# A change to a kernel

A Trainium2 kernel in raw Bass. Each change is traced through the code before it is run; then its result is given, and at the end why.

## The inputs

From the reference program:

~~~python
kernel_name = 'mk_early_fusion_embed_d1_tok_img1024_r4_af8871'
~~~

The reference program's inputs, by name, type and shape:

~~~text
x: float32 [32, 96, 96, 3]
x_txt: int32 [32, 32]
L0_tok_W_proj: float32 [256, 768]
L0_tok_b_proj: float32 [256]
L0_tok_pos_emb: float32 [36, 256]
L0_txt_weights: float32 [1026, 256]
L0_attn_W_x: float32 [512, 256]
L0_attn_b_x: float32 [512]
L0_attn_W_g: float32 [512, 256]
L0_attn_b_g: float32 [512]
L0_attn_conv_w: float32 [512, 1, 3]
L0_attn_conv_b: float32 [512]
L0_attn_A_raw: float32 [512, 16]
L0_attn_B_ssm: float32 [512, 16]
L0_attn_C_ssm: float32 [512, 16]
L0_attn_W_dt: float32 [512, 256]
L0_attn_b_dt: float32 [512]
L0_attn_W_out: float32 [256, 512]
L0_attn_b_out: float32 [256]
L0_attn_ln_g: float32 [256]
L0_attn_ln_b: float32 [256]
L0_ffn_router_w: float32 [4, 256]
L0_ffn_rn_g: float32 [256]
L0_ffn_rn_b: float32 [256]
L0_ffn_w1: float32 [4, 256, 512]
L0_ffn_ln_g: float32 [4, 512]
L0_ffn_ln_b: float32 [4, 512]
L0_ffn_w2: float32 [4, 512, 256]
L0_ffn_on_g: float32 [256]
L0_ffn_on_b: float32 [256]
~~~

## The kernel

This version passes the check below. Parts that the changes do not touch are left out, as marked.

~~~python
from contextlib import ExitStack
import concourse.bass as bass
from concourse import mybir
F32 = mybir.dt.float32
F32R = mybir.dt.float32r
I32 = mybir.dt.int32
U32 = mybir.dt.uint32
ALU = mybir.AluOpType
ACT = mybir.ActivationFunctionType
AX = mybir.AxisListType.X
P = 128
def build_kernel(nc, ins, out):
    B, IMG, _, CH = ins["x"].shape
    LT = ins["x_txt"].shape[1]
    D, PD = ins["L0_tok_W_proj"].shape
    PS = 16
    HP = IMG // PS
    LI = HP * HP
    L = LI + LT
    H, S = ins["L0_attn_A_raw"].shape
    E, _, HF = ins["L0_ffn_w1"].shape
    N = L * B
    NT = N // P
    TPT = P // B
    PARTS = [range(0, 8), range(8, NT)]
    NTI = LI // TPT
    DC, HC = D // P, H // P
    EPS = 1e-5
    BLOCKS = [(n, min(512, N - n)) for n in range(0, N, 512)]
    NB = len(BLOCKS)
    GB = B // 2
    ROWS = GB * HP
    CK = PD // P
    KT = CK // 2
    PWC = PS * CH
    NH0 = NT - NTI
    QN, QH = 16, H // HC // 16
    QC = QH * HC
    NBLK = [(2 * P * len(t) + E * (P - 1)) // P for t in PARTS]
    FIRST = [0, NBLK[0]]
    STRIDE = [len(t) + 1 for t in PARTS]
    NONE = [E * n for n in STRIDE]
    NK = sum(NBLK)
    TAB = (max(NBLK) + 3) // 4 * 4
    DEEP = 8
    FILL = 11
    FILLS = sum((n + FILL) // FILL for n in NONE)
    DX = D + 2
    LR = (L + 15) // 16 * 16
    stack = ExitStack()
    with stack:
        def sb(name, shape, dt=F32):
            return stack.enter_context(nc.sbuf_tensor(name, shape, dt))
        sems = {}
        def sem(name):
            if name not in sems:
                sems[name] = stack.enter_context(nc.semaphore(name))
            return sems[name]
        ident = sb("ident", [P, P])
# ... lines 60 to 64 left out
        rowid = sb("rowid", [P, 1])
# ... lines 66 to 117 left out
        rsum = sb("rsum", [P, NT])
        mA = sb("mA", [2, 1])
        mB = sb("mB", [2, 1])
        slot = sb("slot", [P, NT, 2], U32)
        base = (nc.sbuf_base + 63) // 64 * 64
        def at(name, shape, offset, dt=F32):
            return nc.alloc_sbuf_tensor_at(name, shape, dt, offset=offset)
        def size(*shape):
            n = 4
            for s in shape:
                n *= s
            return (n + 63) // 64 * 64
        def place(start, end, *wanted):
            got = []
            for name, shape, *dt in wanted:
                got.append(at(name, shape, start, *dt))
                start += size(*shape[1:])
            assert start <= end, (wanted[-1][0], start, end)
            return got
        R1 = base
        R2 = R1 + 2 * size(DC, N)
        R3 = R2 + 6 * size(DC, H)
        R4 = R3 + size(5 * N + 4 * B)
        R5 = R4 + size(P, L) + 2 * size(P, B)
        R6 = R5 + 3 * size(L * QC)
        R7 = R6 + size(2, D) + size(D) + 64
        TOP = nc.sbuf_usable_end
        xT_hi, xT_lo = place(R1, R2, ("xT_hi", [P, DC, N], F32R), ("xT_lo", [P, DC, N], F32R))
        h1, x2s = place(R1, R3, ("h1", [P, NT, D]), ("x2s", [P, NT, DX]))
        y, U2 = place(R4, R5, ("y", [P, P, L]), ("U2", [L, 2, P, B]))
        (gb1,) = place(R4 + 3 * size(B, L), R4 + 4 * size(B, L), ("gb1", [P, N]))
        WT = place(R2, R3, *[(f"WT{w}_{v}", [P, DC, H], F32R) for w in ("dt", "x", "g") for v in ("hi", "lo")])
        WT = [WT[0:2], WT[2:4], WT[4:6]]
        AUX = R1 + size(NT, D) + size(NT, DX)
        assert AUX >= R2
        Wo, zjunk, rwt, w1_lo, w1_hi, w2, ong_b, onb_b, ysb, before, beats, ties, ranks, lastk, etab, rowr, toid, tally, sl0, sl1, sl = place(
            AUX, R4, ("Wo", [P, HC, D]), ("zjunk", [P, 2, D]), ("rwt", [E, D]), ("w1_lo", [P, E, DC, HF], F32R),
            ("w1_hi", [P, E, DC, HF], F32R), ("w2", [P, E, HC, D]), ("ong_b", [P, D]), ("onb_b", [P, D]), ("ysb", [P, 2, D]), ("before", [P, E, E]), ("beats", [P, 5, E, E]),
            ("ties", [P, 5, E, E]), ("ranks", [P, 5, E]), ("lastk", [P, 4, E]), ("etab", [1, 48], I32),
            ("rowr", [1, 48], I32), ("toid", [P, 8], U32), ("tally", [P, NT + 2, E]),
            ("sl0", [P, 5, E]), ("sl1", [P, 2, 5]), ("sl", [P, 2, 5, E]))
        RAW = AUX + size(HC, D) + size(2, D) + size(D)
        assert AUX + size(HC, D) + size(2, D) + size(D) <= R2 + 2 * size(DC, H) and RAW + size(E, DC, HF) <= R3
        w1raw = at("w1raw", [P, E, DC, HF], RAW)
        XI, pT_lo1, pT_hi, WpT_hi, WpT_lo, Wpr, Wr0, Wr1, Wr2 = place(
            R3, R5, ("XI", [ROWS, 2, HP, PD]), ("pT_lo1", [P, KT, LI, B], F32R), ("pT_hi", [P, CK, LI, B], F32R),
            ("WpT_hi", [P, CK, D], F32R), ("WpT_lo", [P, CK, D], F32R), ("Wpr", [P, DC, PD]), ("Wr0", [P, HC, D]),
            ("Wr1", [P, HC, D]), ("Wr2", [P, HC, D]))
        Wr = [Wr0, Wr1, Wr2]
        pT_lo = [at("pT_lo0", [P, 2 * DC, N], R1, F32R), pT_lo1]
        ur, hb, gb0 = place(R3, R4, ("ur", [P, 2, N + 2 * B]), ("hb", [P, 2, N]), ("gb0", [P, N]))
        gb = [gb0, gb1]
        posD, tabl, tabl_hi, tabl_lo = place(
            R2 + 4 * size(DC, H), R3, ("posD", [B, LT, B], F32R), ("tabl", [LT + 2, D]), ("tabl_hi", [LT + 2, D], F32R),
            ("tabl_lo", [LT + 2, D], F32R))
        spt, spj = place(R4, R5, ("spt", [P, 4, 512]), ("spj", [P, 2, 512]))
        yT, r1, h0r, xb, xg, bT_hi, bT_lo, hn = place(
            R4 + size(P, L), R5, ("yT", [P, 2, HC, P]),
            ("r1", [P, 4, D]), ("h0r", [P, 4, D]), ("xb", [P, 3, D]), ("xg", [P, 4, DX]), ("bT_hi", [P, 2, DC, P], F32R),
            ("bT_lo", [P, 2, DC, P], F32R), ("hn", [P, 2, HF]))
        got, acc = place(R4, R4 + size(P, L), ("got", [P, DEEP, 2, D]), ("acc", [P, DEEP, D]))
        OH, posb, posb_hi, posb_lo, sel, h0s, xs, tok, tf, zrow = place(
            R5, R6, ("OH", [LT + 2, LT * B], F32R), ("posb", [LI, D]), ("posb_hi", [LI, D], F32R), ("posb_lo", [LI, D], F32R),
            ("sel", [LI, LI, B], F32R), ("h0s", [P, NH0, D]), ("xs", [P, 2, D]), ("tok", [B, LT], I32), ("tf", [B, 8, LT]),
            ("zrow", [QN, (L - 1) * QC // 4]))
        bpb = at("bpb", [LI, D], R5 + size(LT * B) + 2 * size(D))
        (Eb,) = place(R5, R6, ("Eb", [P, HC, L, S]))
        Tb = (place(R5, R6, *[(f"Tb{i}", [LR, L, QC]) for i in range(3)])
              + place(R4 + 2 * size(B, L), R4 + 3 * size(B, L), ("Tb3", [LR, L, QC]))
              + place(R1, R2, *[(f"Tb{i}", [LR, L, QC]) for i in range(4, 8)]))
        TOEP = [0, 1, 2, 3, 0, 1, 2, 3, 0, 1, 2, 4, 5, 6, 7, 0]
        toep_use = lambda q: TOEP[:q].count(TOEP[q]) + 1
        (hr,) = place(R5, R6, ("hr", [P, 3, HC, P]))
        (bo_hl,) = place(AUX + size(HC, D) + size(2, D), R3, ("bo_hl", [2, D], F32R))
        (xT2,) = place(R6, R7, ("xT2", [P, DC, P]))
        (zpad,) = place(R6 + size(H), R7, ("zpad", [P, DX]))
        ones2, ebk = place(R6 + size(H), R7, ("ones2", [2, P], F32R), ("ebk", [P, NK]))
        (busy,) = place(R6, R7, ("busy", [P, 512], F32R))
        (Kk,) = place(R6, TOP, ("Kk", [P, HC, L]))
        (kt,) = place(R6, TOP, ("kt", [LR, QN, QC]))
        Wor = place(R6, TOP, ("Wor0", [P, H]), ("Wor1", [P, H]))
        vec_rows, araw, bcs, amat, atmp, adt, wmix, winv, kio = place(
            R7, TOP, ("vec_rows", [52, P]), ("araw", [P, HC, S]), ("bcs", [P, 2, HC, S]), ("amat", [P, HC, S]),
            ("atmp", [P, HC, S]), ("adt", [P, HC, S]), ("wmix", [P, HC, S]), ("winv", [P, HC, S]), ("kio", [P, L]))
        gsel, past, picked, part_gb, kth, rowf = place(
            R7, TOP, ("gsel", [P, NK, 2, HC]), ("past", [P, E - 1, TAB]), ("picked", [P, E - 1, TAB]),
            ("part_gb", [P, TAB, 2, HC]), ("kth", [P, TAB]), ("rowf", [1, 2, TAB]))
        bo = zjunk[0:2, 1, :]
        h0d = nc.dram_tensor("h0_spill", [NT, P, D], F32).ap()
        xsd = [nc.dram_tensor(f"sorted_x{p}", [(NONE[p] + 1) * P, DX], F32).ap() for p in range(2)]
        yd = nc.dram_tensor("expert_y", [2 * N + NK * P, D], F32).ap()
        kpd = nc.dram_tensor("ssm_kernels", [QN, LR + L - 1, QC], F32).ap()
        bank = [stack.enter_context(nc.psum_tensor(f"bank{i}", [P, 512], F32)) for i in range(8)]
        x = ins["x"]
        img = x.rearrange("(g b) (hp py) w c -> g (b hp) py (w c)", g=2, py=PS)
        w_dram = [ins[n].rearrange("(c p) d -> p c d", p=P) for n in ("L0_attn_W_dt", "L0_attn_W_x", "L0_attn_W_g")]
        def rows(name):
            a = ins[name]
            while len(a.shape) > 1:
                a = a.rearrange("a b -> (a b)")
            return a.rearrange("(r p) -> r p", p=P)
        def vecs(name):
            first = 0
            for n in VECS:
                count = rows(n).shape[0]
                if n == name:
                    return first, count
                first += count
        VECS = ["L0_attn_b_x", "L0_attn_b_g", "L0_attn_b_dt", "L0_attn_conv_b", "L0_ffn_rn_g", "L0_ffn_rn_b",
                "L0_ffn_ln_g", "L0_ffn_ln_b"]
        NV = sum(rows(n).shape[0] for n in VECS)
        bx0, bg0, bdt0, cb0, rng0, rnb0, lng0, lnb0 = (vecs(n)[0] for n in VECS)
        state = lambda n: ins[n].rearrange("(c p) s -> p c s", p=P)
        TILE_ORDER = list(range(NTI, NT)) + list(range(NTI))
        BLOCK_ORDER = [3, 4, 0, 1, 2]
        H0_OUT = [(0, NH0), (NH0, NH0 + 3), (NH0 + 3, NH0 + 6), (NH0 + 6, NT)]
        def ready_tiles(nb):
            t0, t1 = BLOCKS[nb][0] // P, (BLOCKS[nb][0] + BLOCKS[nb][1]) // P
            return 1 + max(TILE_ORDER.index(t) for t in range(t0, t1))
        PREP = [("pos", 0), ("pos", 1), ("vec",)] + [("wp", c) for c in range(0, CK, 2)]
        IMAGES = [("img", half, g, wp) for g in range(2) for wp in range(HP) for half in range(2)]
        WEIGHTS = [("w", w, dc) for w in range(3) for dc in range(DC)]
        A_RING = PREP + IMAGES + WEIGHTS
        LAST_IMAGES = (len(PREP) + len(IMAGES) - 2, len(PREP) + len(IMAGES) - 1)
        A_STEPS = [("ring", q) for q in range(len(PREP))]
        ahead = list(range(len(PREP), len(A_RING)))
        for k in range(NT + 3):
            A_STEPS += [(f"a{s + 1}", TILE_ORDER[k - s]) for s in (3, 2, 1, 0) if 0 <= k - s < NT]
            count = 3 if k < NH0 else 1
            A_STEPS += [("ring", q) for q in ahead[:count]]
            ahead = ahead[count:]
# ... lines 249 to 251 left out
        FB = [list(range(i, min(i + 2, NT))) for i in range(0, NT, 2)]
# ... lines 253 to 260 left out
        RG = [range(0, 4), range(4, 8), range(8, 12), range(12, NT)]
# ... lines 262 to 264 left out
        RUN = 0.1
        HEAD = PARTS[0].stop // 2
        STARTS = dict(tiles=((-228.34, 36.22), (-51.95, 71.10)), blocks=((49.05, 19.06), (417.37, 19.11)),
                      sums=((579.34, 113.82), (1443.32, 34.88)))
        BY_TILE = ["h0in", "yT", "xb", "h0b", "out", "x2T", "lgm", "gat", "fin"]
        BY_GROUP = ["lg", "sel", "rank"]
        BY_PART = ["table", "rel", "wts"]
        BLOCKWISE = ["load", "b1", "b2", "rs", "b3", "b4", "regs"]
        SUMS = ["gat", "fin", "c1w", "c1", "c1s", "c2"]
        AT = {
# ... lines 275 to 305 left out
        def order(who):
            steps = []
            for kind in AT[who]:
                count = NK if kind in BLOCKWISE else NT if kind in BY_TILE + ["scat"] else len(RG) if kind in BY_GROUP else E if kind == "w1s" else 2 if kind in BY_PART else len(FB)
                steps += [(kind, i) for i in range(count) if kind != "regs" or (i - FIRST[block_part(i)]) % 8 == 0]
            return sorted(steps, key=lambda s: place_of(who, *s))
        CONSTS_AT = 8
        AHEAD = 4
        SV = 2 * QN // HC
# ... lines 315 to 317 left out
        def woven(j, nbs):
            v0 = SV * (j - 2)
            return [s for nb in nbs for s in proj(j, [nb]) + ssm(v0 + min(2 * nb, SV), v0 + min(2 * nb + 2, SV))]
        LATE = 2 * SV
        C_STEPS = (proj(1, range(NB)) + turns(0) + [("kT",)] + proj(2, range(NB)) + ssm(0, 4) + turns(1)
# ... lines 323 to 326 left out
        C_RING = [s for s in C_STEPS if s[0] not in ("proj", "ssm")]
        quads = lambda a: a.rearrange("p (m q) -> p q m", q=HC)
        def reached(nb, lag):
            n0, w = BLOCKS[nb]
            return max(0, n0 - lag * B), (N if nb == NB - 1 else n0 + w - lag * B)
        def c_reader(q):
            kind = C_RING[q][0]
            turn = kind == "uT" and (C_RING[q][1] < HC - 1 or C_RING[q][2] % 2 == 0)
            return "act" if kind == "wo" or turn else "dve"
        def y_reader(v):
            return "dve" if v >= LATE and v % 2 else "act"
        def y_read(v):
            who = y_reader(v)
            return who, sum(y_reader(k) == who for k in range(v + 1))
        def c_read(q):
            who = c_reader(q)
            return who, sum(c_reader(k) == who for k in range(q + 1))
        def store(eng, i):
            if aside(i):
                eng.wait_ge(sem("result_pool"), sum(1 for t in range(i + 1) if aside(t)))
            else:
                eng.wait_ge(sem("result"), sum(1 for t in range(i + 1) if not aside(t)))
            eng.dma_start(out[:, TPT * i:TPT * (i + 1), :].rearrange("b t d -> t b d"), acc[:, i % DEEP, :]).then_inc(
                sem(f"out_stored{i % DEEP}"), 16)
        def h0_out(eng):
            for n in range(len(H0_OUT)):
                eng.wait_ge(sem(f"h0_stored{n}"), 32 if n == len(H0_OUT) - 1 else 16)
        def split3(pe, out_ap, a_hi, a_lo, b_hi, b_lo, start, stop):
            pe.matmul(out_ap, a_hi, b_hi, start=start, stop=False)
            pe.matmul(out_ap, a_hi, b_lo, start=False, stop=False)
            return pe.matmul(out_ap, a_lo, b_hi, start=False, stop=stop)
        def copy_b(act, o, i, bias):
            return act.activation(o, i, ACT.Identity, bias=bias)
        def log1p(act, q):
            w = BLOCKS[BLOCK_ORDER[q // HC]][1]
            act.wait_ge(sem("dt_exp"), q + 1)
            act.activation(spt[:, q % 4, 0:w], spt[:, q % 4, 0:w], ACT.Ln, bias=onec[:]).then_inc(sem("dt_ln"), 1)
        def patches(ps):
            return ps[:, 0:KT * ROWS].rearrange("p (k b hp) -> p k hp b", k=KT, hp=HP)
        def patches_hi(half, g, wp):
            return pT_hi[:].rearrange("p c (hp wp) b -> p c hp wp b", wp=HP)[
                :, half * KT:(half + 1) * KT, :, wp, g * GB:(g + 1) * GB]
        def lo_chunk(c):
            return pT_lo[0][:, c, 0:LI * B] if c < KT else pT_lo1[:, c - KT].rearrange("p t b -> p (t b)")
        def patches_lo(half, g, wp):
            a = pT_lo[0][:, 0:KT, 0:LI * B] if half == 0 else pT_lo1[:].rearrange("p c t b -> p c (t b)")
            return a.rearrange("p c (hp wp b) -> p c hp wp b", hp=HP, wp=HP)[:, :, :, wp, g * GB:(g + 1) * GB]
        def turned(eng, step, who):
            q = C_RING.index(step)
            if c_reader(q) != who:
                return
            _, j, k = step
            eng.wait_ge(sem("c_ps"), q + 1)
            if j >= 2:
                eng.wait_ge(sem("ssm_mm"), SV * (j - 1))
            dst = U2[:, j % 2, :, 4 * k:4 * k + 4]
            src = bank[4 + q % 2][0:L, :].rearrange("p (b h) -> p h b", b=4)
            ins_ = (eng.activation(dst, src, ACT.Identity) if who == "act" else eng.tensor_copy(dst, src))
            ins_.then_inc(sem(f"c_read_{who}"), 1)
        def spread(a, w):
            return a.rearrange("p (t o) -> p t o", o=1).broadcast_to([P, w, E])
        block = stack.enter_context(nc.Block())
        @block.sync
        def _(sp):
            sp.dma_start(tok[:], ins["x_txt"]).then_inc(sem("tok_in"), 16)
            at_row = 0
            for n in VECS:
                a = rows(n)
                sp.dma_start(vec_rows[at_row:at_row + a.shape[0], :], a).then_inc(sem("vecs_in"), 16)
                at_row += a.shape[0]
            sp.dma_start(tabl[:], ins["L0_txt_weights"][0:LT + 2, :]).then_inc(sem("table_in"), 16)
            for g in range(2):
                for wp in range(HP):
# ... lines 400 to 403 left out
            for n, (m0, m1) in enumerate(H0_OUT):
                sp.wait_ge(sem("h0_copied"), m1)
                t0 = TILE_ORDER[m0]
                if m0 % NH0 + m1 - m0 <= NH0:
                    sp.dma_start(h0d[t0:t0 + m1 - m0].rearrange("t p d -> p t d"),
                                 h0s[:, m0 % NH0:m0 % NH0 + m1 - m0, :]).then_inc(sem(f"h0_stored{n}"), 16)
                else:
                    cut = NH0 - m0 % NH0
                    sp.dma_start(h0d[t0:t0 + cut].rearrange("t p d -> p t d"),
                                 h0s[:, m0 % NH0:, :]).then_inc(sem(f"h0_stored{n}"), 16)
                    sp.dma_start(h0d[t0 + cut:t0 + m1 - m0].rearrange("t p d -> p t d"),
                                 h0s[:, 0:m1 - m0 - cut, :]).then_inc(sem(f"h0_stored{n}"), 16)
                if n == 0:
                    for k in range(2):
# ... lines 418 to 427 left out
            for p in range(2):
                for n0 in range(0, NONE[p] + 1, FILL):
                    n = min(FILL, NONE[p] + 1 - n0)
                    sp.dma_start(xsd[p][n0 * P:(n0 + n) * P, :].rearrange("(n q) d -> q n d", q=P),
                                 zpad[:].rearrange("q (o d) -> q o d", o=1).broadcast_to([P, n, DX])).then_inc(
                                     sem("xs_zeroed"), 16)
            sp.wait_ge(sem("kt_ready"), 2)
# ... lines 435 to 438 left out
            for q in range(QN):
# ... lines 440 to 447 left out
                if q == 3:
# ... lines 449 to 454 left out
                    for n in range(2):
                        sp.dma_start(bo[n:n + 1, :], ins["L0_attn_b_out"].rearrange("(o d) -> o d", o=1)).then_inc(sem("small_in"), 16)
            for e in range(E):
                sp.dma_start(w1raw[:, e], ins["L0_ffn_w1"][e].rearrange("(c p) h -> p c h", p=P)).then_inc(
# ... lines 459 to 486 left out
                            sp.wait_ge(sem(f"y_stored{n}"), 16 * len(range(n, last, 2)))
                        sp.wait_ge(sem("yT_ps"), NT)
                    if i >= DEEP:
                        sp.wait_ge(sem("cmb"), i - DEEP + 1)
                    sp.dma_start(got[:, i % DEEP], yd[2 * i * P:2 * (i + 1) * P, :].rearrange("(p n) d -> p n d", n=2)).then_inc(
                        sem(f"got_in{i % DEEP}"), 16)
                elif kind == "fin":
                    store(sp, i)
            for k in range(DEEP):
                sp.wait_ge(sem(f"out_stored{k}"), 16 * len(range(k, NT, DEEP)))
        @block.gpsimd
        def _(pool):
            pool.memset(busy[:].bitcast(F32), 1.0).then_inc(sem("busy"), 1)
            pool.memset(ident[:], 0.0).then_inc(sem("ident"), 1)
            pool.wait_ge(sem("ident"), 1)
            pool.affine_select(out=ident[:], in_=ident[:], compare_op=ALU.not_equal, fill=1.0, base=0,
                               pattern=[[-1, P]], channel_multiplier=1).then_inc(sem("ident"), 1)
            pool.iota(rowid[:], pattern=[[0, 1]], base=0, channel_multiplier=1,
                      allow_small_or_imprecise_dtypes=True).then_inc(sem("consts"), 1)
            pool.iota(tf[:, 7, :], pattern=[[1, LT]], base=0, channel_multiplier=0,
                      allow_small_or_imprecise_dtypes=True).then_inc(sem("consts"), 1)
            pool.memset(zrow[:], 0.0).then_inc(sem("consts"), 1)
            pool.memset(zpad[:], 0.0).then_inc(sem("zpad"), 1)
            pool.wait_ge(sem("zpad"), 1)
            pool.memset(zpad[:, D:D + 1], float(4 * N * P)).then_inc(sem("zpad"), 1)
            pool.memset(epsc[:], EPS).then_inc(sem("consts"), 1)
            pool.memset(onec[:], 1.0).then_inc(sem("consts"), 1)
            pool.iota(kio[:], pattern=[[-1, L]], base=L - 1, channel_multiplier=0,
                      allow_small_or_imprecise_dtypes=True).then_inc(sem("consts"), 1)
            for p in range(2):
                pool.iota(ebase[:, p, :], pattern=[[STRIDE[p] * P, E]], base=0, channel_multiplier=0,
                          allow_small_or_imprecise_dtypes=True).then_inc(sem("sort_consts"), 1)
            pool.iota(eids[:], pattern=[[1, E]], base=1, channel_multiplier=0,
                      allow_small_or_imprecise_dtypes=True).then_inc(sem("sort_consts"), 1)
            pool.memset(onem[:], 1.0).then_inc(sem("sort_consts"), 1)
            pool.memset(tri[:], 1.0).then_inc(sem("sort_consts"), 1)
            pool.memset(mA[:], 1.0).then_inc(sem("sort_consts"), 1)
            pool.memset(mB[:], 0.0).then_inc(sem("sort_consts"), 1)
            pool.wait_ge(sem("sort_consts"), 7)
            pool.affine_select(out=tri[:], in_=tri[:], compare_op=ALU.is_gt, fill=0.0, base=0, pattern=[[1, P]],
                               channel_multiplier=-1).then_inc(sem("sort_consts"), 1)
            pool.affine_select(out=mA[:], in_=mA[:], compare_op=ALU.is_ge, fill=0.0, base=0, pattern=[[0, 1]],
                               channel_multiplier=-1).then_inc(sem("sort_consts"), 1)
            pool.affine_select(out=mB[:], in_=mB[:], compare_op=ALU.is_ge, fill=1.0, base=0, pattern=[[0, 1]],
                               channel_multiplier=-1).then_inc(sem("sort_consts"), 1)
            linked = [0]
            def link(ins_):
                linked[0] += 1
                ins_.then_inc(sem("pool_link"), 1)
                pool.wait_ge(sem("pool_link"), linked[0])
            def mark(ins_):
                linked[0] += 1
                ins_.then_inc(sem("pool_link"), 1)
            pool.wait_ge(sem("kernel_sum"), HC)
            pool.wait_ge(sem("c_ps"), len(C_RING))
            pool.wait_ge(sem("xs_zeroed"), 16 * FILLS)
            pool.memset(ones2[:].bitcast(F32), 1.0).then_inc(sem("block_consts"), 1)
            pool.iota(kth[:], pattern=[[1, TAB]], base=0, channel_multiplier=0,
                      allow_small_or_imprecise_dtypes=True).then_inc(sem("block_consts"), 1)
# ... lines 546 to 549 left out
            for p in range(2):
                pool.iota(tally[:, PARTS[p].start + p, :], pattern=[[STRIDE[p] * P, E]], base=0, channel_multiplier=0,
                          allow_small_or_imprecise_dtypes=True).then_inc(sem("block_consts"), 1)
            pool.iota(spare[:], pattern=[[P, NK]], base=2 * N, channel_multiplier=1,
                      allow_small_or_imprecise_dtypes=True).then_inc(sem("block_consts"), 1)
            pool.wait_ge(sem("ssm_mm"), 2 * QN)
# ... lines 556 to 558 left out
            for kind, i in order("pool"):
# ... lines 560 to 563 left out
                elif kind == "scat":
# ... lines 565 to 567 left out
                    for n in range(2):
                        pool.indirect_dma_start(xsd[p], bass.IndirectOffsetOnAxis(ap=slot[:, i, n:n + 1], axis=0),
                                                x2s[:, i, :], None).then_inc(sem("scattered"), 16)
                elif kind == "table":
                    n, f = NBLK[i], FIRST[i]
# ... lines 573 to 604 left out
                elif kind == "b1":
# ... lines 606 to 611 left out
                    link(pool.tensor_scalar(toidf[:], ids[:, 1:2], ebk[:, i:i + 1], ids[:, 0:1], ALU.is_equal, ALU.add))
                    pool.tensor_scalar(toid[:, i % 8:i % 8 + 1], toidf[:], spare[:, i:i + 1], None, ALU.min).then_inc(sem("toid"), 1)
                elif kind == "b4":
                    pool.wait_ge(sem("toid"), i + 1)
                    pool.wait_ge(sem("yo"), i + 1)
                    pool.indirect_dma_start(yd, bass.IndirectOffsetOnAxis(ap=toid[:, i % 8:i % 8 + 1], axis=0),
                                            ysb[:, i % 2, :], None).then_inc(sem(f"y_stored{i % 2}"), 16)
        @block.tensor
        def _(pe):
# ... lines 621 to 635 left out
            def warm(ps, count):
                for _ in range(count):
                    pe.matmul(ps[:], busy[:, 0:P], busy[:], start=True, stop=True)
            pe.wait_ge(sem("busy"), 1)
            warm(bank[0], 16)
            pe.wait_ge(sem("ident"), 2)
            for step in A_STEPS:
                if step[0] == "ring":
# ... lines 644 to 655 left out
                    elif kind == "pos":
                        pe.wait_ge(sem("posb"), 2)
                        k = rest[0]
                        mm = pe.matmul(ps[0:LT + 2, :], ones_b[:, 0:LT + 2],
# ... lines 660 to 680 left out
                elif step[0] == "a1":
# ... lines 682 to 686 left out
                    if i >= NTI:
                        pe.wait_ge(sem("posb"), 9)
                        pe.wait_ge(sem("posb"), 7)
                        at_i = OH[:, (i - NTI) * P:(i - NTI + 1) * P]
                        pe.matmul(ps, at_i, tabl_hi[:], start=True, stop=False)
                        mm = pe.matmul(ps, at_i, tabl_lo[:], start=False, stop=True)
                    else:
                        pe.wait_ge(sem("posb"), 5)
                        pe.wait_ge(sem("a_read"), len(PREP) + len(IMAGES))
                        for c in range(CK):
# ... lines 697 to 732 left out
            def idle(ps, count):
                for _ in range(count):
                    pe.matmul(ps[:], WT[0][0][:, 0, 0:P], WT[0][0][:, 0, :], start=True, stop=True)
# ... lines 736 to 807 left out
            def fill(ps, count):
                for _ in range(count):
                    pe.matmul(ps[:], w1_hi[:, 0, 0, 0:P], w1_hi[:, 0, 0, :], start=True, stop=True)
            FILLS = {("yT", 13): 2, ("out", 13): 3, ("x2T", 10): 7, ("yT", 14): 7, ("lgm", 11): 2, ("yT", 15): 2}
            expert = {}
            for kind, i in order("pe"):
# ... lines 814 to 827 left out
                elif kind == "out":
# ... lines 829 to 834 left out
                    if i == 0:
                        pe.wait_ge(sem("router"), 2 + 2 * DC)
                        pe.wait_ge(sem("block_consts"), 1)
                    pe.matmul(ps, ones2[:], bo_hl[:], start=False, stop=True).then_inc(sem("out_mm"), 1)
                elif kind == "x2T":
                    pe.wait_ge(sem("x2"), i + 1)
# ... lines 841 to 923 left out
        def _(act):
            act.dma_start(Wpr[:], ins["L0_tok_W_proj"].rearrange("(c p) d -> p c d", p=P)).then_inc(sem("wp_in"), 16)
            act.dma_start(araw[:], state("L0_attn_A_raw")).then_inc(sem("araw_in"), 16)
            act.dma_start(posb[:], ins["L0_tok_pos_emb"]).then_inc(sem("pos_in"), 16)
            act.dma_start(bpb[:], ins["L0_tok_b_proj"].partition_broadcast(LI)).then_inc(sem("pos_in"), 16)
            def copy(o, i):
                return act.activation(o, i, ACT.Identity)
# ... lines 931 to 936 left out
            for step in A_STEPS:
# ... lines 938 to 957 left out
                if kind == "a1":
                    act.wait_ge(sem("h0_ps"), m + 1)
                    if m >= NH0:
                        act.wait_ge(sem(f"h0_stored{(m - NH0) // NH0}"), 16)
                        act.wait_ge(sem("x"), m - NH0 + 1)
                    copy(h0s[:, m % NH0, :], bank[4 + m % 2][:, 0:D]).then_inc(sem("h0_copied"), 1)
                elif kind == "a3":
                    act.wait_ge(sem("mv0"), m + 1)
# ... lines 966 to 970 left out
            def u_parts(j, nb):
                n0, w = BLOCKS[nb]
                c = j * NB + nb
                act.wait_ge(sem("u_mm"), c + 1)
                if j >= 2:
                    act.wait_ge(sem("mixed"), NB * (j - 1))
                copy_b(act, ur[:, j % 2, B + n0:B + n0 + w], bank[c % 2][:, 0:w], vec[:, bx0 + j:bx0 + j + 1])
                if j >= 2:
                    act.wait_ge(sem("c_ps"), 1 + max(q for q, s in enumerate(C_RING) if s[0:2] == ("uT", j - 2)))
                act.activation(hb[:, j % 2, n0:n0 + w], bank[c % 2][:, 0:w], ACT.Identity, scale=ncw[:, j, 1:2],
                               bias=vb[:, j:j + 1]).then_inc(sem("v_init"), 1)
            def gate(j, nb):
                n0, w = BLOCKS[nb]
                c = j * NB + nb
                act.wait_ge(sem("g_mm"), c + 1)
                act.activation(gb[j % 2][:, n0:n0 + w], bank[2 + c % 2][:, 0:w], ACT.Sigmoid, bias=nbg[:, j:j + 1],
                               scale=-1.0).then_inc(sem("gate"), 1)
            def time_steps(first, end):
                act.preload_act_table_set("natural_log_exp_and_others")
                for q in range(first, end):
                    w = BLOCKS[BLOCK_ORDER[q // HC]][1]
                    act.wait_ge(sem("dt_capped"), q + 1)
                    act.activation(spt[:, q % 4, 0:w], spt[:, q % 4, 0:w], ACT.Exp).then_inc(sem("dt_exp"), 1)
                    if q > first:
                        log1p(act, q - 1)
                log1p(act, end - 1)
# ... lines 997 to 1123 left out
        def _(dve):
            linked = [0]
            def link(ins_):
                linked[0] += 1
                ins_.then_inc(sem("dve_link"), 1)
                dve.wait_ge(sem("dve_link"), linked[0])
            def mark(ins_):
                linked[0] += 1
                ins_.then_inc(sem("dve_link"), 1)
                return linked[0]
            def need(n):
                dve.wait_ge(sem("dve_link"), n)
            def signal(ins_, name, n):
                ins_.then_inc(sem(name), 1)
                dve.wait_ge(sem(name), n)
            dve.wait_ge(sem("tok_in"), 16)
            dve.wait_ge(sem("consts"), 6)
            jp = tf[:, 7, :]
            link(dve.tensor_copy(tf[:, 0, :], tok[:]))
            link(dve.tensor_scalar(tf[:, 1, :], tf[:, 0, :], 1.0, None, ALU.not_equal))
            link(dve.tensor_tensor_scan(tf[:, 2, :], tf[:, 1, :], tf[:, 1, :], 1.0, ALU.mult, ALU.mult))
            link(dve.scalar_tensor_tensor(tf[:, 3, :], tf[:, 0, :], 4.0, jp, ALU.is_equal, ALU.mult))
            link(dve.tensor_tensor_scan(tf[:, 4, :], tf[:, 3, :], tf[:, 3, :], 0.0, ALU.max, ALU.max))
            link(dve.tensor_tensor(tf[:, 5, :], jp, tf[:, 4, :], ALU.subtract))
            link(dve.scalar_tensor_tensor(tf[:, 6, :], tf[:, 5, :], 1.0, tf[:, 2, :], ALU.add, ALU.mult))
            link(dve.tensor_scalar(tf[:, 5, :], tf[:, 6, :], 1.0, None, ALU.add))
            dve.wait_ge(sem("ident"), 2)
            dve.tensor_tensor(posD[:], tf[:, 5, :].rearrange("p (j o) -> p j o", o=1).broadcast_to([B, LT, B]),
                              ident[0:B, 0:B].rearrange("p (o b) -> p o b", o=1).broadcast_to([B, LT, B]),
                              ALU.mult).then_inc(sem("posb"), 1)
            dve.memset(ones_b[:].bitcast(F32), 1.0).then_inc(sem("posb"), 1)
            dve.wait_ge(sem("araw_in"), 16)
            dve.tensor_scalar(atmp[:], araw[:], 40.0, None, ALU.min).then_inc(sem("a_capped"), 1)
            dve.tensor_copy(sel[:], ident[0:LI, 0:LI].rearrange("p (t o) -> p t o", o=1).broadcast_to([LI, LI, B])
                            ).then_inc(sem("posb"), 1)
            dve.wait_ge(sem("pos_in"), 32)
            link(dve.tensor_tensor(posb[:], posb[:], bpb[:], ALU.add))
            signal(dve.tensor_copy(posb_hi[:], posb[:]), "posb", 4)
            dve.tensor_tensor(posb_lo[:], posb[:], posb_hi[:].bitcast(F32), ALU.subtract).then_inc(sem("posb"), 1)
            dve.wait_ge(sem("table_in"), 16)
            signal(dve.tensor_copy(tabl_hi[:], tabl[:]), "posb", 6)
            dve.tensor_tensor(tabl_lo[:], tabl[:], tabl_hi[:].bitcast(F32), ALU.subtract).then_inc(sem("posb"), 1)
            for step in A_STEPS:
                if step[0] == "ring":
                    q = step[1]
                    kind, *rest = A_RING[q]
                    ps = bank[q % 4]
                    dve.wait_ge(sem("a_ps"), q + 1)
                    if kind == "vec":
                        dve.tensor_copy(vec[:, 0:NV], ps[:, 0:NV]).then_inc(sem("a_read"), 1)
                    elif kind == "wp":
                        c = rest[0]
                        dve.wait_ge(sem("wp_hi"), c // 2 + 1)
                        dve.tensor_tensor(WpT_lo[:, c:c + 2, :].rearrange("p c e -> p (c e)"), ps[:],
                                          WpT_hi[:, c:c + 2, :].rearrange("p c e -> p (c e)").bitcast(F32),
                                          ALU.subtract).then_inc(sem("a_read"), 1)
                    elif kind == "pos":
                        k = rest[0]
                        dve.wait_ge(sem("consts"), 6)
                        signal(dve.tensor_scalar(OH[:, k * 512:(k + 1) * 512], ps[0:LT + 2, :], rowid[0:LT + 2, :], None,
                                                 ALU.is_equal), "posb", 8 + k)
                        dve.sem_inc(sem("a_read"), 1)
                    elif kind == "w":
                        w, dc = rest
                        dve.wait_ge(sem("w_hi"), w * DC + dc + 1)
                        dve.tensor_tensor(WT[w][1][:, dc, :], ps[:], WT[w][0][:, dc, :].bitcast(F32), ALU.subtract
                                          ).then_inc(sem("a_read"), 1)
                    else:
                        half, g, wp = rest
                        dve.wait_ge(sem("img_hi"), q - len(PREP) + 1)
                        dve.tensor_tensor(
                            patches_lo(half, g, wp), patches(ps), patches_hi(half, g, wp).bitcast(F32),
                            ALU.subtract).then_inc(sem("a_read"), 1)
                    continue
                if step[0] == "dt":
                    continue
                kind, i = step
                m = TILE_ORDER.index(i)
                if kind == "a2":
                    dve.wait_ge(sem("h0_copied"), m + 1)
                    link(dve.bn_stats(bst[:], h0s[:, m % NH0, :]))
                    signal(dve.bn_aggr(mv0[:, i, :], bst[:]), "mv0", m + 1)
                elif kind == "a3":
                    dve.wait_ge(sem("sd0"), m + 1)
                    link(dve.reciprocal(rs0[:, i:i + 1], sd0[:, i:i + 1]))
                    if m >= 2:
                        dve.wait_ge(sem("xT_ps"), m - 1)
                    dve.tensor_scalar(xs[:, m % 2, :], h0s[:, m % NH0, :], mv0[:, i, 0:1], rs0[:, i:i + 1], ALU.subtract,
                                      ALU.mult).then_inc(sem("x"), 1)
                elif kind == "a4":
                    dve.wait_ge(sem("xT_hi"), m + 1)
                    dve.tensor_tensor(xT_lo[:, :, i * P:(i + 1) * P],
                                      bank[6 + m % 2][:, 0:D].rearrange("p (c n) -> p c n", c=DC),
                                      xT_hi[:, :, i * P:(i + 1) * P].bitcast(F32), ALU.subtract).then_inc(sem("xT"), 1)
            dve.wait_ge(sem("xT_ps"), NT)
            dve.wait_ge(sem("a_ps"), len(A_RING))
            dve.wait_ge(sem("x"), NT)
            dve.scalar_tensor_tensor(nmr0[:], mv0[:, :, 0], -1.0, rs0[:], ALU.mult, ALU.mult).then_inc(sem("conv_consts"), 1)
            dve.wait_ge(sem("small_in"), 80)
            dve.tensor_scalar(nbg[:], vec[:, bg0:bg0 + HC], -1.0, None, ALU.mult).then_inc(sem("conv_consts"), 1)
            link(dve.tensor_scalar(ncw[:], cw[:], -1.0, None, ALU.mult))
            link(dve.tensor_scalar(ncw[:, :, 1], cw[:, :, 1], -1.0, 1.0, ALU.mult, ALU.add))
            dve.sem_inc(sem("conv_consts"), 1)
            link(dve.tensor_tensor(vb[:], vec[:, bx0:bx0 + HC], ncw[:, :, 1], ALU.mult))
            dve.tensor_tensor(vb[:], vb[:], vec[:, cb0:cb0 + HC], ALU.subtract).then_inc(sem("conv_consts"), 1)
            for k in range(2):
                dve.memset(ur[:, k].rearrange("p (a c) -> p a c", c=B)[:, ::N // B + 1, :], 0.0).then_inc(sem("conv_consts"), 1)
            def convolve(j, nb):
                c, (a, b) = j * NB + nb, reached(nb, 1)
                dve.wait_ge(sem("v_init"), c + 1)
                dve.wait_ge(sem("gate"), c + 1)
                u, v = ur[:, j % 2], hb[:, j % 2, a:b]
                link(dve.scalar_tensor_tensor(v, u[:, a:b], ncw[:, j, 0:1], v, ALU.mult, ALU.add))
                link(dve.scalar_tensor_tensor(v, u[:, 2 * B + a:2 * B + b], ncw[:, j, 2:3], v, ALU.mult, ALU.add))
                link(dve.tensor_tensor(v, v, gb[j % 2][:, a:b], ALU.mult))
                dve.tensor_tensor(v, u[:, B + a:B + b], v, ALU.subtract).then_inc(sem("mixed"), 1)
            def capped(q):
                w, j = BLOCKS[BLOCK_ORDER[q // HC]][1], q % HC
                dve.wait_ge(sem("dt_mm"), q + 1)
                dve.tensor_scalar(spt[:, q % 4, 0:w], bank[4 + q % 4][:, 0:w], vec[:, bdt0 + j:bdt0 + j + 1], 40.0,
                                  ALU.add, ALU.min).then_inc(sem("dt_capped"), 1)
            def taken(k):
                w, j = BLOCKS[BLOCK_ORDER[k // HC]][1], k % HC
                dve.wait_ge(sem("dt_ln"), k + 1)
                if k >= 2:
                    dve.wait_ge(sem("dt_read"), k - 1)
                dve.scalar_tensor_tensor(spj[:, k % 2, 0:w], bank[4 + k % 4][:, 0:w], vec[:, bdt0 + j:bdt0 + j + 1],
                                         spt[:, k % 4, 0:w], ALU.add, ALU.max,
                                         accum_out=dts[:, j, k // HC:k // HC + 1]).then_inc(sem("dt_read"), 1)
# ... lines 1253 to 1274 left out
            link(dve.tensor_scalar(dtc[:], dt1[:], 1.0 / N, 0.001, ALU.mult, ALU.max))
            link(dve.tensor_scalar(dt1[:], dtc[:], 2.0, None, ALU.min))
            dve.tensor_tensor(adt[:], amat[:], dt1[:].rearrange("p (c o) -> p c o", o=1).broadcast_to([P, HC, S]),
                              ALU.mult).then_inc(sem("adt"), 1)
            h0_out(dve)
# ... lines 1280 to 1282 left out
            for j in range(HC):
                dve.tensor_tensor(Eb[:, j], adt[:, j].rearrange("p (o s) -> p o s", o=1).broadcast_to([P, L, S]),
                                  kio[:].rearrange("p (k o) -> p k o", o=1).broadcast_to([P, L, S]),
                                  ALU.mult).then_inc(sem("adt"), 1)
            def kernel_sum(j):
                if j == 0:
                    dve.wait_ge(sem("a_exp"), 3)
                    link(dve.scalar_tensor_tensor(wmix[:], wmix[:], 1.0, winv[:], ALU.subtract, ALU.mult))
                    link(dve.tensor_tensor(wmix[:], wmix[:], bcs[:, 0], ALU.mult))
                    link(dve.tensor_tensor(wmix[:], wmix[:], bcs[:, 1], ALU.mult))
                dve.wait_ge(sem("powers"), j + 1)
                link(dve.tensor_tensor(Eb[:, j], Eb[:, j], wmix[:, j].rearrange("p (o s) -> p o s", o=1).broadcast_to([P, L, S]),
                                       ALU.mult))
                dve.reduce_sum(Kk[:, j, :], Eb[:, j], AX).then_inc(sem("kernel_sum"), 1)
            for j in range(HC):
                kernel_sum(j)
            for step in C_STEPS:
# ... lines 1300 to 1308 left out
                            sem("kt_ready"), 1)
                        dve.wait_ge(sem("kt_ready"), 2)
                        dve.sem_inc(sem("c_read_dve"), 1)
                elif step[0] == "uT":
                    turned(dve, step, "dve")
                elif step[0] == "rw":
                    q = C_RING.index(step)
                    dve.wait_ge(sem("c_ps"), q + 1)
                    signal(dve.tensor_copy(rwT[:].rearrange("p c e -> p (c e)"), bank[4 + q % 2][:, 0:DC * E]), "router", 1)
                    dve.sem_inc(sem("c_read_dve"), 1)
                    for dc in range(DC):
                        dve.tensor_copy(zjunk[:, 0, dc * P:(dc + 1) * P],
                                        vec[:, rnb0 + dc:rnb0 + dc + 1].broadcast_to([P, P])).then_inc(sem("router"), 1)
                        dve.tensor_scalar(rg[:, dc, :], rwT[:, dc, :], vec[:, rng0 + dc:rng0 + dc + 1], None,
                                          ALU.mult).then_inc(sem("router"), 1)
                elif step[0] == "cbc":
                    q = C_RING.index(step)
                    dve.wait_ge(sem("c_ps"), q + 1)
                    dve.tensor_copy(cbc[:], bank[4 + q % 2][:, 0:E]).then_inc(sem("c_read_dve"), 1)
                    dve.wait_ge(sem("small_in"), 160)
                    dve.wait_ge(sem("sort_consts"), 10)
                    link(dve.tensor_copy(bo_hl[:], bo))
                    link(dve.tensor_tensor(bo, bo, bo_hl[:].bitcast(F32), ALU.subtract))
                    link(dve.tensor_scalar(bo, bo, mB[:], None, ALU.mult))
                    dve.scalar_tensor_tensor(bo_hl[:], bo_hl[:].bitcast(F32), mA[:], bo, ALU.mult, ALU.add).then_inc(
                        sem("router"), 1)
                elif step[0] == "ssm" and y_reader(step[1]) == "dve":
                    v = step[1]
                    dve.wait_ge(sem("ssm_mm"), v + 1)
                    dve.tensor_copy(y[:, 4 * v:4 * v + 4, :].rearrange("p k t -> p (k t)"), bank[6 + v % 2][:, 0:4 * L]).then_inc(
                        sem("y_dve"), 1)
            for kind, i in order("dve"):
                if kind == "out":
                    dve.wait_ge(sem("out_mm"), i + 1)
                    dve.wait_ge(sem("xb"), i + 1)
                    if i >= 4:
                        dve.wait_ge(sem("h1"), i - 3)
                    dve.tensor_tensor(r1[:, i % 4, :], bank[out_bank(i)][:, 0:D], xb[:, i % 3, :],
                                      ALU.add).then_inc(sem("r1"), 1)
                elif kind == "ln1a":
                    at_ = []
                    for t in FB[i]:
                        dve.wait_ge(sem("r1"), t + 1)
                        at_.append(mark(dve.bn_stats(bst1[:, t % 2], r1[:, t % 4, :])))
                    for n, t in enumerate(FB[i]):
                        need(at_[n])
                        dve.bn_aggr(mv1[:, t, :], bst1[:, t % 2]).then_inc(sem("mv1"), 1)
                elif kind == "ln1b":
# ... lines 1357 to 1359 left out
                    at_ = [mark(dve.scalar_tensor_tensor(r1[:, t % 4, :], r1[:, t % 4, :], mv1[:, t, 0:1], lng_b[:],
                                                         ALU.subtract, ALU.mult)) for t in tiles]
                    for n, t in enumerate(tiles):
                        need(at_[n])
# ... lines 1364 to 1383 left out
                elif kind == "lg":
# ... lines 1385 to 1390 left out
                    link(dve.tensor_tensor(lg[:, ts, :], lg[:, ts, :],
                                           cbc[:].rearrange("p (o e) -> p o e", o=1).broadcast_to([P, w, E]), ALU.add))
                elif kind == "sel":
                    ts, w = slice(RG[i].start, RG[i].stop), len(RG[i])
                    if i == 0:
# ... lines 1396 to 1404 left out
                    link(dve.reduce_sum(ranks[:, 0:w], beats[:, 0:w], AX))
                    dve.tensor_scalar(chosen[:, ts, :], ranks[:, 0:w], 2.0, None, ALU.is_lt).then_inc(sem("chosen"), 1)
                    dve.tensor_scalar(first[:, ts, :], ranks[:, 0:w], 0.0, None, ALU.is_equal).then_inc(sem("chosen"), 1)
                    dve.tensor_scalar(second[:, ts, :], ranks[:, 0:w], 1.0, None, ALU.is_equal).then_inc(sem("chosen"), 1)
                elif kind == "rank":
                    p, ts, w, ps = part_of(RG[i][0]), slice(RG[i].start, RG[i].stop), len(RG[i]), router_bank(i)
# ... lines 1411 to 1429 left out
                elif kind == "table":
# ... lines 1431 to 1443 left out
                    for e in range(E - 1):
                        dve.tensor_scalar(past[:, e, 0:n], kth[:, 0:n], upto[:, e:e + 1], None, ALU.is_ge).then_inc(
                            sem("past"), 1)
                    dve.wait_ge(sem("past"), E - 1 + E * i)
# ... lines 1448 to 1457 left out
                elif kind == "rel":
                    t0, t1 = PARTS[i].start, PARTS[i].stop
                    ts, w = slice(t0, t1), t1 - t0
                    link(dve.tensor_reduce(rsum[:, ts], lg[:, ts, :], AX, ALU.max))
                    dve.tensor_tensor(gx[:, ts, :], lg[:, ts, :], spread(rsum[:, ts], w), ALU.subtract).then_inc(
                        sem("logit_rel"), 1)
                elif kind == "wts":
# ... lines 1465 to 1477 left out
                elif kind == "w1s":
                    dve.wait_ge(sem("w1_hi"), i + 1)
                    dve.tensor_tensor(w1_lo[:, i], w1raw[:, i], w1_hi[:, i].bitcast(F32), ALU.subtract).then_inc(
                        sem("w1_split"), 1)
                elif kind == "b1":
                    dve.wait_ge(sem("bT_hi"), i + 1)
                    dve.tensor_tensor(bT_lo[:, i % 2], bank[0][:, 0:D].rearrange("p (c n) -> p c n", c=DC),
                                      bT_hi[:, i % 2].bitcast(F32), ALU.subtract).then_inc(sem("bT"), 1)
                elif kind == "b2":
                    dve.wait_ge(sem("hid_mm"), i + 1)
# ... lines 1488 to 1533 left out
def kernel(**inputs):
# ... lines 1535 to 1539 left out
    for name, value in inputs.items():
        a = _np.ascontiguousarray(value)
        arrays[f"in_{name}_dram"] = a
        ins[name] = nc.dram_tensor(f"in_{name}_dram", a.shape, mybir.dt.from_np(a.dtype), kind="ExternalInput").ap()
    batch, seq = inputs["x"].shape[0], 36 + inputs["x_txt"].shape[1]
    out = nc.dram_tensor("out_0_dram", (batch, seq, inputs["L0_tok_W_proj"].shape[0]), F32, kind="ExternalOutput").ap()
# ... lines 1546 to 1549 left out
~~~

## The check

Each version is built for the chip and then run in the instruction-level simulator with its race detector on. The run must end, and the outputs must be finite and agree with the reference within bounds. A version can fail by a data race, a semaphore race, a deadlock, NaN or inf, wrong values, a read of memory that it has not written, or a refusal by the build. The simulator fills memory that was never written with NaN and refuses most reads of bytes that still belong to an earlier tile.

## Change 1, to the kernel above

~~~diff
--- before.py
+++ after.py
@@ -168,8 +168,8 @@
         ur, hb, gb0 = place(R3, R4, ("ur", [P, 2, N + 2 * B]), ("hb", [P, 2, N]), ("gb0", [P, N]))
         gb = [gb0, gb1]
         posD, tabl, tabl_hi, tabl_lo = place(
-            R2 + 4 * size(DC, H), R3, ("posD", [B, LT, B], F32R), ("tabl", [LT + 2, D]), ("tabl_hi", [LT + 2, D], F32R),
-            ("tabl_lo", [LT + 2, D], F32R))
+            R2 + 4 * size(DC, H), R3, ("posD", [B, LT, B], F32R), ("tabl", [LT + 2, D]), ("tabl_hi", [P, D], F32R),
+            ("tabl_lo", [P, D], F32R))
         spt, spj = place(R4, R5, ("spt", [P, 4, 512]), ("spj", [P, 2, 512]))
         yT, r1, h0r, xb, xg, bT_hi, bT_lo, hn = place(
             R4 + size(P, L), R5, ("yT", [P, 2, HC, P]),
@@ -177,8 +177,8 @@
             ("bT_lo", [P, 2, DC, P], F32R), ("hn", [P, 2, HF]))
         got, acc = place(R4, R4 + size(P, L), ("got", [P, DEEP, 2, D]), ("acc", [P, DEEP, D]))
         OH, posb, posb_hi, posb_lo, sel, h0s, xs, tok, tf, zrow = place(
-            R5, R6, ("OH", [LT + 2, LT * B], F32R), ("posb", [LI, D]), ("posb_hi", [LI, D], F32R), ("posb_lo", [LI, D], F32R),
-            ("sel", [LI, LI, B], F32R), ("h0s", [P, NH0, D]), ("xs", [P, 2, D]), ("tok", [B, LT], I32), ("tf", [B, 8, LT]),
+            R5, R6, ("OH", [P, LT * B], F32R), ("posb", [LI, D]), ("posb_hi", [P, D], F32R), ("posb_lo", [P, D], F32R),
+            ("sel", [P, LI, B], F32R), ("h0s", [P, NH0, D]), ("xs", [P, 2, D]), ("tok", [B, LT], I32), ("tf", [B, 8, LT]),
             ("zrow", [QN, (L - 1) * QC // 4]))
         bpb = at("bpb", [LI, D], R5 + size(LT * B) + 2 * size(D))
         (Eb,) = place(R5, R6, ("Eb", [P, HC, L, S]))
@@ -188,10 +188,10 @@
         TOEP = [0, 1, 2, 3, 0, 1, 2, 3, 0, 1, 2, 4, 5, 6, 7, 0]
         toep_use = lambda q: TOEP[:q].count(TOEP[q]) + 1
         (hr,) = place(R5, R6, ("hr", [P, 3, HC, P]))
-        (bo_hl,) = place(AUX + size(HC, D) + size(2, D), R3, ("bo_hl", [2, D], F32R))
+        (bo_hl,) = place(AUX + size(HC, D) + size(2, D), R3, ("bo_hl", [P, D], F32R))
         (xT2,) = place(R6, R7, ("xT2", [P, DC, P]))
         (zpad,) = place(R6 + size(H), R7, ("zpad", [P, DX]))
-        ones2, ebk = place(R6 + size(H), R7, ("ones2", [2, P], F32R), ("ebk", [P, NK]))
+        ones2, ebk = place(R6 + size(H), R7, ("ones2", [P, P], F32R), ("ebk", [P, NK]))
         (busy,) = place(R6, R7, ("busy", [P, 512], F32R))
         (Kk,) = place(R6, TOP, ("Kk", [P, HC, L]))
         (kt,) = place(R6, TOP, ("kt", [LR, QN, QC]))
@@ -505,6 +505,8 @@
                       allow_small_or_imprecise_dtypes=True).then_inc(sem("consts"), 1)
             pool.iota(tf[:, 7, :], pattern=[[1, LT]], base=0, channel_multiplier=0,
                       allow_small_or_imprecise_dtypes=True).then_inc(sem("consts"), 1)
+            for t in (OH, tabl_hi, tabl_lo, sel, posb_hi, posb_lo):
+                pool.memset(t[:].bitcast(F32), 0.0).then_inc(sem("rows_zeroed"), 1)
             pool.memset(zrow[:], 0.0).then_inc(sem("consts"), 1)
             pool.memset(zpad[:], 0.0).then_inc(sem("zpad"), 1)
             pool.wait_ge(sem("zpad"), 1)
@@ -1154,15 +1156,16 @@
             dve.memset(ones_b[:].bitcast(F32), 1.0).then_inc(sem("posb"), 1)
             dve.wait_ge(sem("araw_in"), 16)
             dve.tensor_scalar(atmp[:], araw[:], 40.0, None, ALU.min).then_inc(sem("a_capped"), 1)
-            dve.tensor_copy(sel[:], ident[0:LI, 0:LI].rearrange("p (t o) -> p t o", o=1).broadcast_to([LI, LI, B])
+            dve.wait_ge(sem("rows_zeroed"), 6)
+            dve.tensor_copy(sel[0:LI], ident[0:LI, 0:LI].rearrange("p (t o) -> p t o", o=1).broadcast_to([LI, LI, B])
                             ).then_inc(sem("posb"), 1)
             dve.wait_ge(sem("pos_in"), 32)
             link(dve.tensor_tensor(posb[:], posb[:], bpb[:], ALU.add))
-            signal(dve.tensor_copy(posb_hi[:], posb[:]), "posb", 4)
-            dve.tensor_tensor(posb_lo[:], posb[:], posb_hi[:].bitcast(F32), ALU.subtract).then_inc(sem("posb"), 1)
+            signal(dve.tensor_copy(posb_hi[0:LI], posb[:]), "posb", 4)
+            dve.tensor_tensor(posb_lo[0:LI], posb[:], posb_hi[0:LI].bitcast(F32), ALU.subtract).then_inc(sem("posb"), 1)
             dve.wait_ge(sem("table_in"), 16)
-            signal(dve.tensor_copy(tabl_hi[:], tabl[:]), "posb", 6)
-            dve.tensor_tensor(tabl_lo[:], tabl[:], tabl_hi[:].bitcast(F32), ALU.subtract).then_inc(sem("posb"), 1)
+            signal(dve.tensor_copy(tabl_hi[0:LT + 2], tabl[:]), "posb", 6)
+            dve.tensor_tensor(tabl_lo[0:LT + 2], tabl[:], tabl_hi[0:LT + 2].bitcast(F32), ALU.subtract).then_inc(sem("posb"), 1)
             for step in A_STEPS:
                 if step[0] == "ring":
                     q = step[1]
@@ -1180,7 +1183,7 @@
                     elif kind == "pos":
                         k = rest[0]
                         dve.wait_ge(sem("consts"), 6)
-                        signal(dve.tensor_scalar(OH[:, k * 512:(k + 1) * 512], ps[0:LT + 2, :], rowid[0:LT + 2, :], None,
+                        signal(dve.tensor_scalar(OH[0:LT + 2, k * 512:(k + 1) * 512], ps[0:LT + 2, :], rowid[0:LT + 2, :], None,
                                                  ALU.is_equal), "posb", 8 + k)
                         dve.sem_inc(sem("a_read"), 1)
                     elif kind == "w":
@@ -1327,10 +1330,11 @@
                     dve.tensor_copy(cbc[:], bank[4 + q % 2][:, 0:E]).then_inc(sem("c_read_dve"), 1)
                     dve.wait_ge(sem("small_in"), 160)
                     dve.wait_ge(sem("sort_consts"), 10)
-                    link(dve.tensor_copy(bo_hl[:], bo))
-                    link(dve.tensor_tensor(bo, bo, bo_hl[:].bitcast(F32), ALU.subtract))
+                    link(dve.memset(bo_hl[:].bitcast(F32), 0.0))
+                    link(dve.tensor_copy(bo_hl[0:2], bo))
+                    link(dve.tensor_tensor(bo, bo, bo_hl[0:2].bitcast(F32), ALU.subtract))
                     link(dve.tensor_scalar(bo, bo, mB[:], None, ALU.mult))
-                    dve.scalar_tensor_tensor(bo_hl[:], bo_hl[:].bitcast(F32), mA[:], bo, ALU.mult, ALU.add).then_inc(
+                    dve.scalar_tensor_tensor(bo_hl[0:2], bo_hl[0:2].bitcast(F32), mA[:], bo, ALU.mult, ALU.add).then_inc(
                         sem("router"), 1)
                 elif step[0] == "ssm" and y_reader(step[1]) == "dve":
                     v = step[1]
~~~

### Trace

1. The hunks, in order.
 - `tabl_hi`, `tabl_lo`: rows LT + 2 become P; free sizes are unchanged.
 - `OH`, `posb_hi`, `posb_lo`, `sel`: rows become P; free sizes are unchanged.
 - `bo_hl`, `ones2`: rows 2 become P.
 - Pool: six memsets, each incrementing `rows_zeroed`, placed after the `tf` iota and before the `zrow` memset.
 - DVE: a wait for `rows_zeroed` >= 6 before `sel`; the writes of `sel`, `posb_hi`, `posb_lo`, `tabl_hi`, `tabl_lo` and `OH` are cut to their old rows.
 - DVE, `cbc`: a memset of `bo_hl`, then writes of rows 0:2.

2. Sizes. The kernel passes `seq = 36 + LT`, so LI = 36. The `pos` ring step fills `OH` in two pieces of 512 columns, giving LT * B = 1024. The "wp" subtraction takes two chunks of D across one 512-column bank, so D = 256. LT = B = 32 then fits: N = 68 * 32 = 2176, NT = 17, and five blocks as in `BLOCK_ORDER`. These values are inferred; the finding below does not depend on them.

3. Do the larger partition counts move any address? `place` advances by `size(*shape[1:])`, which ignores the first dimension. Every address therefore stays put, no space sum grows, and the asserts see the same totals. What does change is the set of partitions covered.

4. Are the new operands legal? Each Pool memset writes SBUF through a 4-byte F32 view of an F32R tensor, the form `busy` and `ones_b` already have. No PSUM operand is involved. The slices `[0:LI]`, `[0:LT + 2]` and `[0:2]` start at partition 0. Shapes agree: `sel[0:LI]` is [36, 32-wide repeats] against a broadcast to [LI, LI, B], and `OH[0:LT + 2, ...]` matches `ps[0:LT + 2, :]`.

5. Are the zeros in place before the matmuls read 128 rows? `pool.memset(...).then_inc(sem("rows_zeroed"), 1)` runs for six tensors, raising the semaphore from 0 to 6. DVE waits for 6, the full count, before `sel`, so it does not matter in what order the increments come. PE reads `OH` after `posb` >= 9 and `tabl_hi`/`tabl_lo` after `posb` >= 7, and those increments come from DVE instructions later than that wait. The read side is ordered.

6. Does anything wait inside a cycle? Pool's new memsets have no waits before them other than `ident` >= 1, which Pool itself supplies. DVE's wait depends on Pool alone. No deadlock arises, and the six increments have one consumer value, so no semaphore race is seen either.

7. Who else writes the bytes of the six zeroed tensors at the start? Take the offsets in R5 in bytes. `OH` is at 0 and takes size(1024) = 4096. `posb` is at 4096 and takes size(256) = 1024. `posb_hi` is at 5120. `posb_lo` is at 6144. Then `sel` is at 7168.
 The separate line is `bpb = at("bpb", [LI, D], R5 + size(LT * B) + 2 * size(D))`, which is R5 + 4096 + 2048 = R5 + 6144. So `bpb` occupies exactly the columns of `posb_lo`, in rows 0 to 35. Symbolically the two offsets are the same sum, so this holds for any sizes.

8. In the version before the change, is that alias ordered? `bpb` was filled by DMA, DVE waited `pos_in` >= 32, added `bpb` into `posb` under `link`, and only after the `posb_hi` signal wrote `posb_lo`. The overwrite came after the last read, so the alias was closed.

9. Is the new memset of `posb_lo` ordered with the DMA into `bpb`? The DMA is `act.dma_start(bpb[:], ins["L0_tok_b_proj"].partition_broadcast(LI)).then_inc(sem("pos_in"), 16)`, the fourth DMA of the ACT queue, with no wait printed before it. The memset is the sixth in Pool's loop, `posb_lo` being last in the tuple. Before it, Pool waits only for `sem("ident")` >= 1, its own increment. Pool never waits for `pos_in` ahead of this point, and ACT never waits for `rows_zeroed` ahead of the DMA. The Trainium skill's overview states that engines run in parallel and synchronise only through semaphores, and none joins these two.
 DVE's two waits, `rows_zeroed` >= 6 and `pos_in` >= 32, come after both writers; they order the read after each but do not order the writers between themselves. Two writes to rows 0 to 35, 1024 bytes per row, are unordered on every schedule.

10. What would the values be? If the memset lands last, `bpb` reads as zero and the projection bias disappears from `posb`. If the DMA lands last, rows 36 to 127 stay zero and the result is right. The values depend on timing, while the missing order does not.

11. The other zeroed tensors. `tabl` is loaded by DMA at its own offset, before `tabl_hi`, so the two do not overlap. `tabl_hi` and `tabl_lo` share columns with the third weight pair of `WT`, whose chunks are written late in `A_RING`, after DVE's earlier `pos` work. The printed early DMAs into R5 are `posb`, `bpb` and `tok`; `posb` and `tok` have their own ranges. `h0s`, `xs` and `tf` also lie apart from the six.

12. The `cbc` hunk. `bo_hl` starts where `rwt` starts. Its transposes end before `c_ps` reaches the "rw" count, and the DVE is past that step. The memset, copy, subtract and multiply are joined by `link`, so each same-engine read after write has a semaphore. PE's read of `bo_hl` waits for the `router` count, raised by the final write. `ones2` is memset across P rows after `kernel_sum`, `c_ps` and `xs_zeroed`; the readers of the aliased `zpad` and `Wor1` are in part left out, so nothing is claimed from them.

13. Weighing. Step 9 is certain from the printed lines and met at the very start: the Pool memset of `posb_lo` and the ACT-queue DMA into `bpb` write the same bytes with nothing between them. Wrong bias values are only one schedule's consequence, and rank below. The forecast is that the race detector reports this pair of writes first.

Verdict before the run: it fails with a data race (chance of passing: 3 in 100).

### Result

The version failed with a data race.

~~~text
RaceCondition: Single-core race (core 0)
WRITE(bpb_123) without proper synchronization with prior op WRITE(posb_lo_116) which is Pool instruction #16, but this WRITE is only synchronized with Pool instructions through #4. The current op is SDMA packets on HWDGE queue of Activation (qActDynamicHW) engines 0,1,2,3,4,5,6,7,8,9,10,11 (#3 on engine 0).
Prior Instruction I-1022 :  PL Memset out=[dt.float32@posb_lo_116_set:[[256, 128], [1, 256]]] mode=Const constant=0  update:S[rows_zeroed]++1
Current Instruction I-6326 : ACT DMACopy out=[dt.float32@bpb_123_set:[[256, 36], [1, 256]]] in=[dt.float32@in_L0_tok_b_proj_dram_set:[[0, 36], [1, 256]]] queue=qActDynamicHW mode=Copy oob_is_err=True cce_op=AluOpType.bypass single_packet=False ant_dge_precooked=True  update:S[pos_in]+=16
  Fil
~~~

## Trying a fix

Step 9 found it: Pool instruction #16, the `posb_lo` memset raising `rows_zeroed`, is the unordered prior write; the current write is ACT's `bpb` DMA, synchronized with Pool only through #4. The message's end is cut. The DMA needs a wait for all six memsets.

~~~diff
--- before.py
+++ after.py
@@ -928,4 +928,5 @@
             act.dma_start(araw[:], state("L0_attn_A_raw")).then_inc(sem("araw_in"), 16)
             act.dma_start(posb[:], ins["L0_tok_pos_emb"]).then_inc(sem("pos_in"), 16)
+            act.wait_ge(sem("rows_zeroed"), 6)
             act.dma_start(bpb[:], ins["L0_tok_b_proj"].partition_broadcast(LI)).then_inc(sem("pos_in"), 16)
             def copy(o, i):
~~~

Six is the full count, so every Pool memset precedes the `bpb` DMA; DVE then reads `bpb` after `pos_in` and overwrites it as before. Pool needs nothing from ACT before those memsets, so no cycle forms, and no address or later count changes. The remaining risk is a second race hidden by this early one, likely around the taller `ones2` or `bo_hl`, where some readers of aliased bytes are left out. That risk looks small. Chance of passing: 83 in 100.

The patched version passed the check.

The pass confirms that the wait closes the reported race, with no second fault behind it in the simulator; the patched version was not run on a chip. It cures the fault and keeps the whole change. It holds the `bpb` DMA, and what follows it on ACT, until the six memsets are done. By reading, clearing `posb_lo` on DVE after the linked add would also serve, if DVE's wait for `rows_zeroed` were cut to the five memsets left on Pool; that was not run. The forecast's "every Pool memset precedes" is too wide: the `zrow` and `zpad` memsets follow the six.

## Why change 1 failed

The deciding rule is in the Trainium skill's overview: engines synchronise only through semaphores. Before the change these bytes had one early writer, the DMA, and DVE overwrote them only after `pos_in` >= 32, the linked add and the `posb_hi` signal. A chip is exposed too: a late memset would zero the bias (not run).

The trace in hindsight. Step 9, resting on the offset sum in step 7, decided it; both steps hold. The message's access patterns confirm the inferred D = 256 and LI = 36. Step 10's outcome with the memset landing last was not run. The patched version keeps all six Pool memsets, the `bo_hl` memset and the wider `ones2`, so its pass shows no race from them in the simulator. That bears on steps 11 and 12, of which step 12 rested partly on left-out lines for the earlier use of `bo_hl`'s bytes and for `Wor1`.

To carry over. When an early clear is added to a buffer placed by offset, list every other name at those bytes, hand-placed ones included, and check that the new first write is ordered with each of their writers and readers.
